# A change to a kernel

A Trainium2 kernel in raw Bass. Each change is traced through the code before it is run; then its result is given, and at the end why.

## The inputs

The reference program's inputs, by name, type and shape:

~~~text
L0_attn_h_t: float32 [1, 2048, 128]
L0_attn_W_DQ: float32 [128, 32]
L0_attn_b_DQ: float32 [32]
L0_attn_W_UQ: float32 [32, 1024]
L0_attn_b_UQ: float32 [1024]
L0_attn_W_DKV: float32 [128, 32]
L0_attn_b_DKV: float32 [32]
L0_attn_W_UK: float32 [32, 1024]
L0_attn_b_UK: float32 [1024]
L0_attn_W_UV: float32 [32, 1024]
L0_attn_b_UV: float32 [1024]
L0_attn_W_QR: float32 [32, 256]
L0_attn_b_QR: float32 [256]
L0_attn_W_KR: float32 [128, 32]
L0_attn_b_KR: float32 [32]
L0_attn_W_O: float32 [1024, 128]
L0_attn_b_O: float32 [128]
L0_ffn_gate_w: float32 [8, 128]
L0_ffn_down_w: float32 [8, 64, 128]
L0_ffn_down_b: float32 [8, 64]
L0_ffn_up_w: float32 [8, 128, 64]
L0_ffn_up_b: float32 [8, 128]
L1_attn_W_emb: float32 [2048, 128]
L1_attn_W_anchor: float32 [64, 64]
L1_attn_W_out: float32 [128, 1024]
L1_attn_b_out: float32 [128]
L1_ffn_w_gate: float32 [128, 8]
L1_ffn_w_g: float32 [8, 128, 176]
L1_ffn_w_u: float32 [8, 128, 176]
L1_ffn_w_d: float32 [8, 176, 128]
~~~

## The kernel

This version passes the check below. Parts that the changes do not touch are left out, as marked.

~~~python
from contextlib import ExitStack
import concourse.bass as bass
from concourse import mybir
ALU = mybir.AluOpType
ACT = mybir.ActivationFunctionType
AX = mybir.AxisListType
F32 = mybir.dt.float32
F32R = mybir.dt.float32r
U32 = mybir.dt.uint32
P = 128
BLK = 512
TPB = BLK // P
EPS = 1e-5
def build_kernel(nc, d, out):
    S, D = d["L0_attn_h_t"].shape[1:]
    NT = S // P
    NB = S // BLK
    C = d["L0_attn_W_DQ"].shape[1]
# ... lines 19 to 25 left out
    with ctx:
        def sb(name, shape, dt=F32):
            return ctx.enter_context(nc.sbuf_tensor(name, shape, dt))
        def sem(name):
            return ctx.enter_context(nc.semaphore(name))
        ps = ctx.enter_context(nc.psum_tensor("ps", [P, 8, BLK], F32))
        X = sb("X", [P, NT, D])
        ident = sb("ident", [P, P])
        ones_row = sb("ones_row", [1, P])
        mhalf = sb("mhalf", [P, TPB])
        E = d["L0_ffn_gate_w"].shape[0]
        BN = d["L0_ffn_down_w"].shape[1]
# ... lines 38 to 40 left out
        M1 = d["L1_ffn_w_g"].shape[2]
# ... lines 42 to 49 left out
        half_eye = sb("half_eye", [P, BN])
        iota8 = sb("iota8", [P, E])
# ... lines 52 to 58 left out
        g_bias = sb("g_bias", [P, D])
        spread = sb("spread", [P, E, M1], F32R)
# ... lines 61 to 70 left out
        hT = sb("hT", [P, NB, BLK])
        hn = sb("hn", [P, NT, D])
        prep = ExitStack()
        def sb(name, shape, dt=F32, stack=prep):
            return stack.enter_context(nc.sbuf_tensor(name, shape, dt))
        spread_f = sb("spread_f", [P, E, M1])
# ... lines 77 to 92 left out
        def sb(name, shape, dt=F32):
            return ctx.enter_context(nc.sbuf_tensor(name, shape, dt))
        anchors2 = sb("anchors2", [P, P])
# ... lines 96 to 118 left out
        def sb(name, shape, dt=F32, stack=attn):
            return stack.enter_context(nc.sbuf_tensor(name, shape, dt))
# ... lines 121 to 129 left out
        key = sb("key", [P, KBUF, S], F32R)
        q_rows = sb("q_rows", [P, NB, BLK], F32R)
        q_cols = sb("q_cols", [P, NB, BLK], F32R)
# ... lines 133 to 144 stand in the diff
        s_wT_ps, s_wT, s_place = sem("s_wT_ps"), sem("s_wT"), sem("s_place")
        s_a_ps, s_wah, s_wal, s_kb_ps, s_kb = sem("s_a_ps"), sem("s_wah"), sem("s_wal"), sem("s_kb_ps"), sem("s_kb")
        s_bias, s_bkm = sem("s_bias"), sem("s_bkm")
        s_kk_ps, s_cq_ps, s_val_ps = sem("s_kk_ps"), sem("s_cq_ps"), sem("s_val_ps")
        s_kkh, s_cqh, s_kk, s_cq, s_val, s_qcol = (sem(n) for n in ("s_kkh", "s_cqh", "s_kk", "s_cq", "s_val", "s_qcol"))
        s_g_ps, s_g, s_b_ps, s_gb, s_gbias = sem("s_g_ps"), sem("s_g"), sem("s_b_ps"), sem("s_gb"), sem("s_gbias")
        RING = NT
        CPB = NT // 2
        NBLK = H * NB
        NCHUNK = NBLK * CPB
        NG = P // C
        NW = NT // (2 * NG)
        VSUM = (2, 3)
        ADDS = NT - NG - len(VSUM)
# ... lines 159 to 165 stand in the diff
        den_sb = sb("den_sb", [P, BLK])
        den = sb("den", [P, 2, NG, TPB])
        mx = sb("mx", [P, 2, TPB, 4])
        u_sb = sb("u_sb", [P, 2, BLK])
        dsum = sb("dsum", [P, 2, TPB])
        rden = sb("rden", [P, 2, TPB])
        s_aside = sem("s_aside")
        s_kps, s_kh, s_key = sem("s_kps"), sem("s_kh"), sem("s_key")
        s_mps, s_mrd, s_sel = sem("s_mps"), sem("s_mrd"), sem("s_nmx")
        s_shift = sem("s_shift")
# ... lines 176 to 181 stand in the diff
        turn = 0
        for x in range(2 * LEAD):
            place_item(("rows", x), 3 + x % 4)
        for n in range(NBLK):
            todo = []
            for slot in range(CPB):
                lin = CPB * n + slot + LEAD
                if lin < NCHUNK:
                    todo += [("rows", 2 * lin), ("rows", 2 * lin + 1)]
                if slot == 0 and n + KLEAD < NBLK:
# ... lines 192 to 210 stand in the diff
            return late.enter_context(nc.sbuf_tensor(name, shape, dt))
        hT_hi = sb("hT_hi", [P, S], F32R)
        hT_lo = sb("hT_lo", [P, S], F32R)
        w_hi = [sb(f"w_hi{n}", [P, E * M1], F32R) for n in range(3)]
        with ExitStack() as over:
            w_lo = [over.enter_context(nc.sbuf_tensor(f"w_lo{n}", [P, E * M1], F32R)) for n in range(3)]
        w_raw = [sb(f"w_raw{n}", [P, E * M1]) for n in range(3)]
        cen = emb[:, :, :].rearrange("p (b t) d -> p b (t d)", b=2).rearrange("p b (h a) -> p b h a", a=A)
        prb_hT = hT[:, :, :].rearrange("p (b x) n -> p b (x n)", b=2).rearrange("p b (h a) -> p b h a", a=A)
# ... lines 220 to 235 left out
        def layernorm(tag, wait_x, whole, by_scalar=NB, signals=None, first=0):
            names = ("st", "mv", "ve", "rstd", "hn", "ps", "hT", "lo") + (("nmr", "hns") if by_scalar < NB else ())
            s = signals or {n: sem(f"s_{tag}_{n}") for n in names}
# ... lines 239 to 266 left out
            def norm(eng, b):
# ... lines 268 to 295 left out
        s_an_ps, s_an, s_up_ps, s_upx, s_wo_ps, s_wo = (sem(n) for n in ("s_an_ps", "s_an", "s_up_ps", "s_upx", "s_wo_ps", "s_wo"))
        s_wa_ps, s_wa2, s_wa_lo, s_wv_ps, s_wv = sem("s_wa_ps"), sem("s_wa2"), sem("s_wa_lo"), sem("s_wv_ps"), sem("s_wv")
        s_sumd, s_pool_ps, s_pooled, s_lg, s_gv, s_ge, s_oh = (sem(n) for n in ("s_sumd", "s_pool_ps", "s_pooled", "s_lg", "s_gv", "s_ge", "s_oh"))
# ... lines 299 to 332 left out
        ln0, ln0_stats, ln0_pool, ln0_norm, ln0_pe, ln0_act, _, _ = layernorm("ln0", lambda dve, b: dve.wait_ge(s_acc, NBLK - NB + b + 1), True, NB,
                                                                                   ln_signals, NB)
        ln1, ln1_stats, ln1_pool, ln1_norm, ln1_pe, ln1_act, ln1_lo, ln1_normed = layernorm("ln1", lambda dve, b: dve.wait_ge(s_x2, b + 1), False, 1)
        with nc.Block() as block:
            @block.sync
            def _(sp):
# ... lines 339 to 373 left out
                sp.dma_start(b_out[:, :], d["L1_attn_b_out"].rearrange("(a n) -> a n", a=1).to_broadcast([P, D])).then_inc(ld_l1a, 16)
                def denominators(n):
                    sp.wait_ge(s_densb, n + 1)
                    if n >= 2:
                        sp.wait_ge(s_rden, 2 * (n - 1))
                    with nc.allow_non_contiguous_dma("4 x 128 x 4 words"):
                        for g in range(NG):
                            sp.dma_start(den[:, n % 2, g, :], den_sb[C * g:C * g + 1, :].rearrange("a (p i) -> a p i", i=TPB)).then_inc(s_dend, 16)
                for n in range(NBLK):
                    k = n % NB
                    if n >= 2:
                        denominators(n - 2)
# ... lines 386 to 388 left out
                    else:
                        sp.wait_ge(s_sc, NT * (n - NB + 1))
                    with nc.allow_non_contiguous_dma("128 x 4 words into one row"):
# ... lines 392 to 398 stand in the diff
                                 d[f"L1_ffn_{name}"].rearrange("e d m -> d e m")).then_inc(ld_l1f, 16)
                sp.dma_start(w_raw[2][:, :].rearrange("p (c n) -> p c n", c=CH),
                             d["L1_ffn_w_d"].rearrange("e m d -> (e m) d").rearrange("(c p) d -> p c d", p=P)).then_inc(ld_l1f, 16)
                out_v = out.rearrange("a (t p) d -> p (a t) d", p=P)
                for b in range(NB):
                    sp.wait_ge(s_x4, b + 1)
                    sp.dma_start(out_v[:, TPB * b:TPB * (b + 1), :], X[:, TPB * b:TPB * (b + 1), :]).then_inc(s_out, 16)
                sp.wait_ge(s_out, 16 * NB)
            @block.scalar
            def _(act):
# ... lines 409 to 445 left out
                def queries_hi(b, bank):
                    act.wait_ge(s_cq_ps, b + 1)
                    act.activation(q_rows[:, b, :], ps[:, bank, :], ACT.Identity, bias=unit[:, B_CQM:B_CQM + 1],
                                   scale=unit[:, M_CQ:M_CQ + 1]).then_inc(s_cqh, 1)
                def absorbed_hi(m):
                    act.wait_ge(s_a_ps, m + 1)
                    act.copy(wa_hi[:, 4 * m:4 * (m + 1), :], ps[:, A_BANK[m], :].rearrange("p (h c) -> p h c", h=4)).then_inc(s_wah, 1)
                def folded():
                    for m in range(2):
                        act.wait_ge(s_g_ps, m + 1)
                        act.copy(proj[:, 4 * m:4 * (m + 1), :], ps[:, BANK["folded", m], :].rearrange("p (h n) -> p h n", h=4)).then_inc(s_g, 1)
                def keys_hi(e, bank):
# ... lines 458 to 461 left out
                    act.activation(key[:, h % KBUF, b * BLK:(b + 1) * BLK], ps[:, bank, :], ACT.Identity, bias=kcol_m[:, h:h + 1],
                                   scale=unit[:, M_KEY:M_KEY + 1]).then_inc(s_kh, 1)
                def sums(n):
                    act.wait_ge(s_pv, NW * (n + 1))
                    if n >= 2:
                        act.wait_ge(s_ops, n - 1)
                    act.copy(u_sb[:, n % 2, :].rearrange("r (i p) -> r i p", i=TPB),
                             ps[:, U, :].rearrange("r (p i) -> r i p", i=TPB)).then_inc(s_usb, 1)
                def sums_out(n):
# ... lines 471 to 477 stand in the diff
                    if g >= RING and t == 0:
                        act.wait_ge(s_pv, NW * (n - 1) + 1)
                        act.wait_ge(s_sum, ADDS * (n - 1) + 6)
                    elif g >= RING and t == NT // 2:
                        act.wait_ge(s_pv, NW * n)
                        act.wait_ge(s_sum, ADDS * n)
                    act.activation(prob[:, g % RING, :], ps[:, g % 3, :], ACT.Exp, scale=SCALE).then_inc(s_exp, 1)
# ... lines 485 to 502 left out
                latents_hi(3, 2)
                keys_hi(2, U)
                keys_hi(3, 0)
# ... lines 506 to 517 stand in the diff
                            if n < 2:
                                queries_hi(n + 2, BANK["queries", n + 2])
                        if t == 12 and n == 0:
                            folded()
                        exponential(n, t)
# ... lines 523 to 531 stand in the diff
                act.wait_ge(s_up_ps, 1)
                act.copy(up_x[:, :, :], ps[:, 7, :].rearrange("p (j n) -> p j n", j=E // 2)).then_inc(s_upx, 1)
                ln0_act(act, 2, 3)
                def anchors_hi(m):
                    act.wait_ge(s_wa_ps, m + 1)
                    act.copy(w_a_hi[:, m * BLK:(m + 1) * BLK], ps[:, 7 - 2 * m, :]).then_inc(s_wa2, 1)
# ... lines 538 to 546 left out
                for m in range(2):
                    act.wait_ge(s_wo_ps, m + 1)
                    act.copy(w_oT[:, 4 * m:4 * (m + 1), :], ps[:, 1 + m, :].rearrange("p (h n) -> p h n", h=4)).then_inc(s_wo, 1)
# ... lines 550 to 556 left out
                act.copy(sel_dT[:, :], ps[:, 3, 0:P]).then_inc(s_sdT, 1)
# ... lines 558 to 648 left out
            def _(pool):
                done = [0]
                def step(ins):
                    ins.then_inc(s_const, 1)
                    done[0] += 1
                    pool.wait_ge(s_const, done[0])
# ... lines 655 to 662 left out
                def one_at(c, r):
                    step(pool.affine_select(out=unit[:, c:c + 1], in_=unit[:, c:c + 1], compare_op=ALU.not_equal, fill=1.0, base=-r,
                                            pattern=[[0, 1]], channel_multiplier=1))
                step(pool.memset(ident[:, :], 0.0))
                step(pool.affine_select(out=ident[:, :], in_=ident[:, :], compare_op=ALU.not_equal, fill=1.0, base=0,
                                        pattern=[[-1, P]], channel_multiplier=1))
                step(pool.memset(mhalf[:, :], -0.5))
                step(pool.memset(place[:, :], 0.0))
                for x in range(3):
                    step(pool.affine_select(out=place[:, x * C:(x + 1) * C], in_=place[:, x * C:(x + 1) * C], compare_op=ALU.not_equal,
                                            fill=1.0, base=0, pattern=[[-1, C]], channel_multiplier=1))
                pool.affine_select(out=place[:, ONE0:ONE1], in_=place[:, ONE0:ONE1], compare_op=ALU.not_equal, fill=1.0, base=-C,
                                   pattern=[[0, 2]], channel_multiplier=1).then_inc(s_place, 1)
# ... lines 676 to 684 left out
                step(pool.memset(unit[2 * C:3 * C, M_CQ:M_CQ + 1], 1.0))
                step(pool.memset(unit[2 * C:P, M_KK:M_KK + 1], 1.0))
# ... lines 687 to 689 left out
                pool.wait_ge(ld_p, 16 * N_LD_P)
                pool.tensor_tensor(b_kk[:, 1:2], b_kk[:, 0:1], unit[:, M_KK:M_KK + 1], ALU.mult).then_inc(s_bkm, 1)
                pool.tensor_tensor(unit[:, B_CQM:B_CQM + 1], unit[:, B_CQ:B_CQ + 1], unit[:, M_CQ:M_CQ + 1], ALU.mult).then_inc(s_bias, 1)
# ... lines 693 to 741 stand in the diff
                        done += 1
                        pool.wait_ge(s_sum, done)
                    for x in (2, 3):
                        pool.wait_ge(s_exp, NT * n + NG * g + x + 1)
# ... lines 746 to 760 stand in the diff
                pool.tensor_copy(gate1_hi[:, :], gate1[:, :]).then_inc(s_g1, 1)
                pool.wait_ge(s_g1, 1)
                pool.tensor_tensor(gate1_lo[:, :], gate1[:, :], gate1_hi[:, :].bitcast(F32), ALU.subtract).then_inc(s_g1, 1)
                pool.wait_ge(s_b0, 1)
                pool.wait_ge(ln0["hn"], 2 * NT)
                for b in range(NB):
                    xb = X[:, TPB * b:TPB * (b + 1), :]
                    pool.tensor_tensor(xb, xb, bias0[:, :].unsqueeze(1).to_broadcast([P, TPB, D]), ALU.add).then_inc(s_xb, 1)
# ... lines 769 to 771 left out
                for t in range(NT + 1):
                    if t < NT - 1:
# ... lines 774 to 776 left out
                        pool.tensor_tensor(phalf[t % 2], prb[t % 3][:, :, 0:A // 2], prb[t % 3][:, :, A // 2:A], ALU.add).then_inc(s_half, 1)
                    if t >= 1:
# ... lines 779 to 782 left out
                        pool.tensor_tensor(nrm[u % 3][:, :, :], prb[u % 3],
                                           trec[:, u % 2, :].unsqueeze(2).to_broadcast([P, H1, A]), ALU.mult).then_inc(s_nr, 1)
                        if 4 <= u < 4 + NB:
                            b = u - 4
                            xb = X[:, TPB * b:TPB * (b + 1), :]
# ... lines 788 to 803 left out
            def _(dve):
                def norm_stats(b):
                    dve.wait_ge(ld_x[b], 16)
                    for i in range(TPB):
                        dve.bn_stats(stats[:, b % 2, i, :], X[:, TPB * b + i, :]).then_inc(s_st, 1)
# ... lines 809 to 811 left out
                def norm(b):
# ... lines 813 to 816 left out
                def latents_lo(b, bank):
                    cols = slice(b * BLK, (b + 1) * BLK)
                    dve.wait_ge(s_kkh, b + 1)
                    dve.scalar_tensor_tensor(out=kk[:, cols], in0=ps[:, bank, :], scalar=b_kk[:, 0:1], in1=kk[:, cols].bitcast(F32),
                                             op0=ALU.add, op1=ALU.subtract).then_inc(s_kk, 1)
                def queries_lo(b, bank):
                    dve.wait_ge(s_cqh, b + 1)
                    dve.scalar_tensor_tensor(out=q_rows[:, b, :], in0=ps[:, bank, :], scalar=unit[:, B_CQ:B_CQ + 1],
                                             in1=q_rows[:, b, :].bitcast(F32), op0=ALU.add, op1=ALU.subtract).then_inc(s_cq, 1)
                def absorbed_lo(m):
                    dve.wait_ge(s_wah, m + 1)
                    heads = slice(4 * m, 4 * (m + 1))
                    dve.tensor_tensor(wa_lo[:, heads, :], ps[:, A_BANK[m], :].rearrange("p (h c) -> p h c", h=4),
                                      wa_hi[:, heads, :].bitcast(F32), ALU.subtract).then_inc(s_wal, 1)
                def keys_lo(e, bank):
                    h, b = e // NB, e % NB
                    part_of = key[:, h % KBUF, b * BLK:(b + 1) * BLK]
                    dve.wait_ge(s_kh, e + 1)
                    dve.scalar_tensor_tensor(out=part_of, in0=ps[:, bank, :], scalar=kcol[:, h:h + 1], in1=part_of.bitcast(F32),
# ... lines 836 to 841 stand in the diff
                        dve.tensor_reduce(mx[:, n % 2, c % TPB, at:at + 1], ps[:, BANK["rows", 2 * lin + j], :], AX.X,
                                          ALU.max).then_inc(s_mrd, 1)
                def minus_max(n):
                    dve.wait_ge(s_mrd, 2 * CPB * (n + 1))
                    if n >= 2:
                        dve.wait_ge(s_shift, 16 * (n - 1))
                    dve.tensor_reduce(nmx[:, n % 2, :], mx[:, n % 2, :, :], AX.X, ALU.max, negate=True).then_inc(s_sel, 1)
                def begin_sum(n, g):
                    t = NT * n + NG * g
                    if n >= 2:
# ... lines 852 to 864 stand in the diff
                    dve.tensor_scalar(kcol[:, heads], ps[:, bank, KB_AT + 4 * m:KB_AT + 4 * (m + 1)], unit[:, E_SH:E_SH + 1], None,
                                      ALU.add).then_inc(s_kb, 1)
                    dve.wait_ge(s_kb, 2 * m + 1)
                    dve.tensor_scalar(kcol_m[:, heads], kcol[:, heads], unit[:, M_KEY:M_KEY + 1], None, ALU.mult).then_inc(s_kb, 1)
                def values():
# ... lines 870 to 881 stand in the diff
                    dve.wait_ge(s_rden, 2 * n + 2)
                    for i in range(TPB):
                        xt = X[:, TPB * k + i, :]
                        last = dve.scalar_tensor_tensor(out=xt, in0=ps[:, BANK["out", n], i * P:(i + 1) * P], scalar=rden[:, n % 2, i:i + 1], in1=xt,
                                                        op0=ALU.mult, op1=ALU.add)
                    last.then_inc(s_acc, 1)
# ... lines 888 to 912 left out
                keys_lo(2, U)
                keys_lo(3, 0)
                for lin in range(2, CPB):
                    chunk_max(lin)
                    if lin == 4:
                        dve.wait_ge(s_b_ps, 1)
# ... lines 919 to 927 stand in the diff
                    for slot in range(CPB):
                        lin = CPB * n + slot + LEAD
                        if lin < NCHUNK:
                            chunk_max(lin)
                        if slot == 1 and n + KLEAD < H * NB:
# ... lines 933 to 960 stand in the diff
                dve.tensor_reduce(hsum[:, NB:NB + 1], hsum[:, 0:NB - 1], AX.X, ALU.add).then_inc(s_pooled, 1)
                ln0_norm(dve, 3)
                dve.wait_ge(s_pool_ps, 1)
                dve.wait_ge(s_pooled, 1)
                dve.tensor_tensor(pooled[:, :], ps[:, 0, AT_POOL:AT_POOL + 1], hsum[:, NB:NB + 1], ALU.add).then_inc(s_pooled, 1)
                done = [0]
                def step(ins):
                    ins.then_inc(s_gv, 1)
                    done[0] += 1
                    dve.wait_ge(s_gv, done[0])
# ... lines 971 to 976 left out
                dve.tensor_tensor(g8[:, OH0:OH1 + 1, :], iota8[0:1, :].unsqueeze(1).to_broadcast([1, 2, E]),
                                  g8[:, IDX, 0:2].unsqueeze(2).to_broadcast([1, 2, E]), ALU.is_equal).then_inc(s_oh, 1)
                dve.wait_ge(s_oh_ps, 2)
                dve.tensor_tensor(sel[:, :, :, :].rearrange("p j k c -> p (j k) c"), half_eye[:, :].unsqueeze(1).to_broadcast([P, E, BN]),
                                  ps[:, 0, AT_OH:AT_OH + E].unsqueeze(2).to_broadcast([P, E, BN]), ALU.mult).then_inc(s_pick, 1)
# ... lines 982 to 995 left out
                def stream0(b):
                    dve.wait_ge(s_y0_ps, b + 1)
                    dve.wait_ge(s_xb, b + 1)
                    xb = X[:, TPB * b:TPB * (b + 1), :]
# ... lines 1000 to 1055 left out
                def stream(b):
                    dve.wait_ge(s_o1_ps, b + 1)
                    dve.wait_ge(s_xo, b + 1)
                    xb = X[:, TPB * b:TPB * (b + 1), :]
# ... lines 1060 to 1108 left out
                for n in range(NS):
# ... lines 1110 to 1135 left out
                    if n % CH == 8 and n > CH or n == NS - 1:
                        o = n // CH if n == NS - 1 else n // CH - 1
                        dve.wait_ge(s_yt_ps, o + 1)
                        xb = X[:, TPB * o:TPB * (o + 1), :]
                        dve.tensor_tensor(xb, ps[:, 7, :].rearrange("p (i n) -> p i n", i=TPB), xb, ALU.add).then_inc(s_x4, 1)
            @block.tensor
            def _(pe):
# ... lines 1143 to 1151 left out
                def spin(count, bank):
                    for _ in range(count):
                        pe.matmul(ps[:, bank, 0:P], ident[:, :], ident[:, :], start=True, stop=True)
                def latents(b, bank):
                    pe.matmul(ps[:, bank, :], w_kk[:, :], hT[:, b, :], start=True, stop=True).then_inc(s_kk_ps, 1)
                def queries(b, bank):
                    pe.matmul(ps[:, bank, :], w_cq[:, :], hT[:, b, :], start=True, stop=True).then_inc(s_cq_ps, 1)
                def values(t):
                    return pe.matmul(ps[:, U, t * C:(t + 1) * C], hT[:, t // TPB, t % TPB * P:(t % TPB + 1) * P], w_kk[:, 0:C],
                                     start=True, stop=True)
# ... lines 1162 to 1167 left out
                def key_biases(m, bank):
                    for h in range(4 * m, 4 * (m + 1)):
                        last = pe.matmul(ps[:, bank, KB_AT + h:KB_AT + h + 1], uqT[:, h, :], ukb[:, h:h + 1], start=True, stop=True)
                    last.then_inc(s_kb_ps, 1)
# ... lines 1172 to 1185 left out
                def half_rows(lin, j):
# ... lines 1187 to 1191 left out
                    if h == 0 and c == 0 and j == 0:
                        pe.wait_ge(s_cq, k + 1)
                    c0 = (2 * half + j) * BLK
                    pe.matmul(ps[:, BANK["rows", 2 * lin + j], :], q_rows[:, k, i * P:(i + 1) * P], key[:, h % KBUF, c0:c0 + BLK],
                              start=True, stop=True).then_inc(s_mps, 1)
                def rows(lin):
                    half_rows(lin, 0)
                    half_rows(lin, 1)
                def scores(n, t):
# ... lines 1201 to 1203 left out
                    if g >= 3:
                        pe.wait_ge(s_exp, g - 2)
                    pe.matmul(ps[:, g % 3, :], key[:, n // NB % KBUF, t * P:(t + 1) * P], q_cols[:, n % NB, :],
                              start=True, stop=True).then_inc(s_sc, 1)
                def bank_read(item):
                    kind, x = BEFORE[item]
                    if kind == "rows":
                        pe.wait_ge(s_mrd, x + 1)
                    elif kind == "keys":
                        pe.wait_ge(s_key, x + 1)
                    elif kind == "queries":
# ... lines 1215 to 1220 stand in the diff
                        pe.wait_ge(s_acc, x + 1)
                def output(n):
                    bank_read(("out", n))
                    pe.wait_ge(s_usb, n + 1)
                    if n == 0:
                        pe.wait_ge(s_g, 2)
                    for i in range(TPB):
                        last = pe.matmul(ps[:, BANK["out", n], i * P:(i + 1) * P], u_sb[:, n % 2, i * P:(i + 1) * P], proj[:, n // NB, :],
                                         start=True, stop=True)
                    last.then_inc(s_ops, 1)
                def weighted(n, w):
                    if w == 0 and n >= 1:
# ... lines 1233 to 1254 stand in the diff
                pe.wait_ge(ld_k, 16 * N_LD_K)
                pe.wait_ge(s_zero, 2)
                pe.wait_ge(s_hT, 1)
# ... lines 1258 to 1272 left out
                pe.wait_ge(s_wal, 1)
                pe.wait_ge(s_kk, 1)
                pe.wait_ge(s_cq, 1)
# ... lines 1276 to 1295 left out
                rows(3)
                for h in range(H):
                    last = pe.matmul(ps[0:1, 1, 0:D], uvT[:, h, C:C1], w_o[:, h, :], start=(h == 0), stop=(h == H - 1))
                last.then_inc(s_b_ps, 1)
                chunks_read(3)
                rows(4)
                chunks_read(4)
                rows(5)
# ... lines 1304 to 1323 stand in the diff
                        scores(n, 2 * slot)
                        if lin < NCHUNK:
                            bank_read(("rows", 2 * lin))
                            half_rows(lin, 0)
                        scores(n, 2 * slot + 1)
                        if lin < NCHUNK:
                            bank_read(("rows", 2 * lin + 1))
                            half_rows(lin, 1)
                        if slot == 0 and n + KLEAD < H * NB:
                            bank_read(("keys", n + KLEAD))
                            keys(n + KLEAD, BANK["keys", n + KLEAD])
# ... lines 1335 to 1374 stand in the diff
                last.then_inc(s_up_ps, 1)
                pe.wait_ge(ln0["hT"], NB + 1)
                ln0_pe(pe, 2, 3)
                for m in range(2):
                    for q in range(4):
                        hp = 4 * m + q
                        last = pe.transpose(ps[:, 1 + m, q * P:(q + 1) * P], w_out[:, hp * P:(hp + 1) * P], ident[:, :])
                    last.then_inc(s_wo_ps, 1)
                def anchor_weights(m):
                    if m == 0:
                        pe.wait_ge(s_upx, 1)
                    else:
                        pe.wait_ge(s_acc, NBLK)
# ... lines 1388 to 1656 left out
def kernel(**inputs):
# ... lines 1658 to 1668 left out
    for i, (shape, dtype) in enumerate(_OUTS):
        dt = _mybir.dt.from_np(_np.dtype(dtype))
        outs.append(nc.dram_tensor(f"out_{i}_dram", shape, dt, kind="ExternalOutput").ap())
# ... lines 1672 to 1675 left out
~~~

## The check

Each version is built for the chip and then run in the instruction-level simulator with its race detector on. The run must end, and the outputs must be finite and agree with the reference within bounds. A version can fail by a data race, a semaphore race, a deadlock, NaN or inf, wrong values, a read of memory that it has not written, or a refusal by the build. The simulator fills memory that was never written with NaN and refuses most reads of bytes that still belong to an earlier tile.

## Change 1, to the kernel above

~~~diff
--- before.py
+++ after.py
@@ -133,12 +133,13 @@
         val = sb("val", [P, NT, C])
         proj = sb("proj", [P, H, D])
         ones_v = sb("ones_v", [P, C])
+        mean_v = sb("mean_v", [P, 1])
         nmx = sb("nmx", [P, 2, TPB], F32R)
         E_SH, E_ONE, M_KEY, M_CQ, M_KK, B_CQ, B_CQM = range(7)
         ld_x = [sem(f"ld_x{b}") for b in range(NB)]
         ld_k, ld_p, ld_u, ld_q, ld_w = sem("ld_k"), sem("ld_p"), sem("ld_u"), sem("ld_q"), sem("ld_w")
         N_LD_K, N_LD_P, N_LD_U, N_LD_Q, N_LD_W = 3, 7, 4, 4, 5
-        N_ONES, N_CONST = 16, 17
+        N_ONES, N_CONST = 16, 18
         s_const, s_zero, s_unit = sem("s_const"), sem("s_zero"), sem("s_unit")
         s_st, s_mv, s_ve, s_rstd, s_hn = sem("s_st"), sem("s_mv"), sem("s_ve"), sem("s_rstd"), sem("s_hn")
         s_hT_ps, s_hT = sem("s_hT_ps"), sem("s_hT")
@@ -159,7 +160,7 @@
         LEAD = CPB + 2
         KLEAD = NB
         U = 7
-        A_BANK = (4, U)
+        A_BANK = (4, 2)
         KB_AT = H * C1
         prob = sb("prob", [P, RING, BLK])
         part = sb("part", [P, 2, NG, BLK])
@@ -176,6 +177,7 @@
         s_sc, s_exp, s_pv, s_sum = sem("s_sc"), sem("s_exp"), sem("s_pv"), sem("s_sum")
         s_usb, s_ops, s_rden, s_acc = sem("s_usb"), sem("s_ops"), sem("s_rden"), sem("s_acc")
         s_ones, s_densb, s_dend = sem("s_ones"), sem("s_densb"), sem("s_dend")
+        s_den_ps = sem("s_den_ps")
         BANK, BEFORE, holds = {}, {}, {}
         def place_item(item, bank):
             BANK[item], BEFORE[item], holds[bank] = bank, holds.get(bank), item
@@ -192,19 +194,18 @@
                     todo += [("keys", n + KLEAD)] + ([("queries", n + 2)] if n < 2 else [])
                 if slot == 5 and n == 0:
                     todo += [("folded", 0), ("folded", 1)]
-                if slot == 3 and 1 <= n < NBLK - 1:
+                if slot == 3 and 2 <= n < NBLK - 1:
+                    todo.append(("out", n - 2))
+                if slot == 4 and 1 <= n < NBLK - 1:
                     todo.append(("sums", n - 1))
-                if slot == 7 and 1 <= n < NBLK - 1:
+                if slot == 7 and n == NBLK - 2:
                     todo.append(("out", n - 1))
             for item in todo:
                 place_item(item, 3 + turn % 4)
                 turn += 1
-        for item, bank in ((("norm", 0), 3), (("sums", NBLK - 2), 6), (("norm", 1), 4), (("out", NBLK - 2), 5),
-                           (("sums", NBLK - 1), 6), (("out", NBLK - 1), 5)):
+        for item, bank in ((("sums", NBLK - 1), 6), (("norm", 0), 3), (("sums", NBLK - 2), 5), (("out", NBLK - 2), 5), (("norm", 1), 4),
+                           (("out", NBLK - 1), 5)):
             place_item(item, bank)
-        LAST_SUMS = 7
-        def added(n):
-            return ADDS if n < NBLK - 1 else ADDS - 5
         attn.close()
         late = ctx.enter_context(ExitStack())
         def sb(name, shape, dt=F32):
@@ -392,7 +393,6 @@
                         sp.dma_start(q_cols[SH:SH + 1, k, :].bitcast(F32).rearrange("a (p i) -> a p i", i=TPB),
                                      nmx[:, n % 2, :].bitcast(F32)).then_inc(s_shift, 16)
                 denominators(NBLK - 2)
-                denominators(NBLK - 1)
                 sp.wait_ge(s_acc, NBLK)
                 for n, name in enumerate(("w_g", "w_u")):
                     sp.dma_start(w_raw[n][:, :].rearrange("p (e m) -> p e m", e=E),
@@ -471,7 +471,11 @@
                     act.wait_ge(s_ones, n + 1)
                     if n >= 1:
                         act.wait_ge(s_dend, 16 * NG * n)
-                    act.copy(den_sb[:, :], ps[:, BANK["sums", n], :]).then_inc(s_densb, 1)
+                    if n < NBLK - 1:
+                        act.copy(den_sb[:, :], ps[:, BANK["sums", n], :]).then_inc(s_densb, 1)
+                    else:
+                        act.copy(den_sb[:, :].rearrange("r (i p) -> r i p", i=TPB),
+                                 ps[:, BANK["sums", n], :].rearrange("r (p i) -> r i p", i=TPB)).then_inc(s_densb, 1)
                 def exponential(n, t):
                     g = NT * n + t
                     act.wait_ge(s_sc, g + 1)
@@ -506,12 +510,12 @@
                 act.wait_ge(s_b_ps, 2)
                 act.copy(g_bias[:, :], ps[:, 1, 0:D]).then_inc(s_gbias, 1)
                 absorbed_hi(1)
-                queries_hi(1, 2)
+                queries_hi(1, 0)
                 for n in range(NBLK):
                     for t in range(NT):
                         if t == 4 and n >= 1:
                             sums(n - 1)
-                        if t == 8 and n >= 1:
+                        if t == (10 if n < NBLK - 1 else 8) and n >= 1:
                             sums_out(n - 1)
                         if t == 2 and n + KLEAD < H * NB:
                             keys_hi(n + KLEAD, BANK["keys", n + KLEAD])
@@ -523,9 +527,10 @@
                         if n == NBLK - 1 and t == 8:
                             ln0_act(act, 0, 3)
                 ln0_act(act, 1, 4)
+                sums_out(NBLK - 1)
                 sums(NBLK - 1)
-                sums_out(NBLK - 1)
                 act.wait_ge(s_an_ps, 1)
+                act.wait_ge(s_aside, NB + 1)
                 act.copy(anchors2[0:A, 0:A], ps[0:A, 0, 0:A]).then_inc(s_an, 1)
                 act.copy(anchors2[A:P, A:P], ps[0:A, 0, 0:A]).then_inc(s_an, 1)
                 act.activation(gate0T[:, :], ps[:, 0, AT_GATE:AT_GATE + E], ACT.Copy, scale=1.0 / S).then_inc(s_an, 1)
@@ -693,49 +698,41 @@
                 rstd_of(3)
                 step(pool.memset(ones_row[:, :], 1.0))
                 step(pool.memset(ones_v[:, :], 1.0))
+                step(pool.memset(mean_v[:, :], 1.0 / C))
                 assert done[0] == N_CONST
                 def columns(b):
                     pool.wait_ge(s_cq, b + 1)
                     pool.tensor_copy(q_cols[:, b, :].rearrange("r (p i) -> r i p", i=TPB),
                                      q_rows[:, b, :].bitcast(F32).rearrange("r (i p) -> r i p", i=TPB)).then_inc(s_qcol, 1)
                     pool.wait_ge(s_qcol, b + 1)
-                columns(0)
-                columns(1)
                 def add_bias(b):
                     pool.wait_ge(s_gbias, 1)
                     xb = X[:, TPB * b:TPB * (b + 1), :]
-                    return pool.tensor_tensor(xb, xb, g_bias[:, :].unsqueeze(1).to_broadcast([P, TPB, D]), ALU.add)
+                    pool.tensor_tensor(xb, xb, g_bias[:, :].unsqueeze(1).to_broadcast([P, TPB, D]), ALU.add).then_inc(s_aside, 1)
                 def spread_row(r, rows):
                     v = spread_f[r:r + rows, :, :]
-                    return pool.affine_select(out=v, in_=v, compare_op=ALU.is_equal, fill=0.0, base=0,
-                                              pattern=[[-1, E], [0, M1]], channel_multiplier=1)
-                def aside(n):
-                    if n < NB:
-                        ins = add_bias(n)
-                    elif n == NB:
-                        ins = pool.memset(spread_f[:, :, :], 1.0)
-                    elif n == NB + 1:
-                        ins = spread_row(0, 32)
-                    elif n == NB + 2:
-                        ins = spread_row(32, E)
-                    elif n == NB + 3:
-                        ins = pool.tensor_copy(spread[:, :, :], spread_f[:, :, :])
-                    elif n == NB + 4:
-                        ins = pool.tensor_tensor(half_eye[:, :], ident[:, 0:BN], ident[:, BN:P], ALU.add)
-                    elif n == NB + 5:
-                        ins = pool.iota(iota8[:, :], [[1, E]], base=0, channel_multiplier=0, allow_small_or_imprecise_dtypes=True)
-                    else:
-                        ins = pool.memset(anchors2[:, :], 0.0)
-                    ins.then_inc(s_aside, 1)
-                    pool.wait_ge(s_aside, n + 1)
+                    step(pool.affine_select(out=v, in_=v, compare_op=ALU.is_equal, fill=0.0, base=0,
+                                            pattern=[[-1, E], [0, M1]], channel_multiplier=1))
+                columns(0)
+                step(pool.memset(spread_f[:, :, :], 1.0))
+                spread_row(0, 32)
+                spread_row(32, E)
+                step(pool.tensor_copy(spread[:, :, :], spread_f[:, :, :]))
+                step(pool.tensor_tensor(half_eye[:, :], ident[:, 0:BN], ident[:, BN:P], ALU.add))
+                step(pool.iota(iota8[:, :], [[1, E]], base=0, channel_multiplier=0, allow_small_or_imprecise_dtypes=True))
+                add_bias(0)
+                add_bias(1)
+                columns(1)
+                add_bias(2)
+                add_bias(3)
                 def sums(n, g):
                     total = part[:, n % 2, g, :]
                     p = [prob[:, (NT * n + t) % RING, :] for t in range(NG * g, NG * (g + 1))]
-                    done = ADDS * n + (3 * g - sum(x < g for x in VSUM) if n < NBLK - 1 or g == 0 else 3)
+                    done = ADDS * n + 3 * g - sum(x < g for x in VSUM)
                     if n >= 2 and g == 0:
                         pool.wait_ge(s_ones, n - 1)
                     if g in VSUM:
-                        pool.wait_ge(s_sumd, len(VSUM) * n + (VSUM.index(g) + 1 if n < NBLK - 1 else 4))
+                        pool.wait_ge(s_sumd, len(VSUM) * n + VSUM.index(g) + 1)
                     else:
                         pool.wait_ge(s_exp, NT * n + NG * g + 2)
                         pool.tensor_tensor(total, p[0], p[1], ALU.add).then_inc(s_sum, 1)
@@ -746,15 +743,14 @@
                         pool.tensor_tensor(total, total, p[x], ALU.add).then_inc(s_sum, 1)
                         done += 1
                         pool.wait_ge(s_sum, done)
-                for n in range(NBLK):
-                    for g in range(NG) if n < NBLK - 1 else (0, VSUM[0]):
+                for n in range(NBLK - 1):
+                    for g in range(NG):
                         sums(n, g)
-                        if n >= NBLK - 2 and g == 0:
-                            ln0_pool(pool, n - (NBLK - 2))
-                        if g == 0 and n < 2 * NB + 3:
-                            aside(n)
-                            if n < 2:
-                                columns(n + 2)
+                        if g == 0 and n < 2:
+                            columns(n + 2)
+                        if n == NBLK - 2 and g >= 2:
+                            ln0_pool(pool, g - 2)
+                pool.memset(anchors2[:, :], 0.0).then_inc(s_aside, 1)
                 ln0_pool(pool, 2)
                 ln0_pool(pool, 3)
                 pool.wait_ge(ld_l0, 16 * N_LD_L0)
@@ -836,6 +832,12 @@
                                              op0=ALU.add, op1=ALU.subtract).then_inc(s_key, 1)
                 def chunk_max(lin):
                     n, c = lin // CPB, lin % CPB
+                    if lin < LEAD:
+                        at = 2 * (c // TPB)
+                        dve.wait_ge(s_mps, 2 * lin + 2)
+                        dve.tensor_reduce(mx[:, n % 2, c % TPB, at:at + 2], ps[:, BANK["rows", 2 * lin]:BANK["rows", 2 * lin] + 2, :], AX.X,
+                                          ALU.max).then_inc(s_mrd, 2)
+                        return
                     for j in range(2):
                         at = 2 * (c // TPB) + j
                         dve.wait_ge(s_mps, 2 * lin + j + 1)
@@ -852,13 +854,6 @@
                         dve.wait_ge(s_ones, n - 1)
                     dve.wait_ge(s_exp, t + 2)
                     dve.tensor_tensor(part[:, n % 2, g, :], prob[:, t % RING, :], prob[:, (t + 1) % RING, :], ALU.add).then_inc(s_sumd, 1)
-                def end_sum(n, g, done):
-                    t = NT * n + NG * g
-                    total = part[:, n % 2, g, :]
-                    for x in (2, 3):
-                        dve.wait_ge(s_exp, t + x + 1)
-                        dve.wait_ge(s_sumd, done + x - 2)
-                        dve.tensor_tensor(total, total, prob[:, (t + x) % RING, :], ALU.add).then_inc(s_sumd, 1)
                 def key_biases(m, bank):
                     heads = slice(4 * m, 4 * (m + 1))
                     dve.wait_ge(s_kb_ps, m + 1)
@@ -870,12 +865,17 @@
                     dve.wait_ge(s_val_ps, 1)
                     dve.tensor_tensor(val[:, :, :], ps[:, U, :].rearrange("p (t c) -> p t c", c=C),
                                       b_v[:, :].unsqueeze(1).to_broadcast([P, NT, C]), ALU.add).then_inc(s_val, 1)
+                def denominators(n):
+                    if n < NBLK - 1:
+                        dve.wait_ge(s_dend, 16 * NG * (n + 1))
+                        dve.tensor_reduce(dsum[:, n % 2, :], den[:, n % 2, :, :].rearrange("p g i -> p i g"), AX.X, ALU.add).then_inc(s_rden, 1)
+                        dve.wait_ge(s_rden, 2 * n + 1)
+                        dve.reciprocal(rden[:, n % 2, :], dsum[:, n % 2, :]).then_inc(s_rden, 1)
+                    else:
+                        dve.wait_ge(s_den_ps, 1)
+                        dve.reciprocal(rden[:, n % 2, :], ps[:, BANK["sums", n], 0:TPB]).then_inc(s_rden, 2)
                 def accumulate(n):
                     k = n % NB
-                    dve.wait_ge(s_dend, 16 * NG * (n + 1))
-                    dve.tensor_reduce(dsum[:, n % 2, :], den[:, n % 2, :, :].rearrange("p g i -> p i g"), AX.X, ALU.add).then_inc(s_rden, 1)
-                    dve.wait_ge(s_rden, 2 * n + 1)
-                    dve.reciprocal(rden[:, n % 2, :], dsum[:, n % 2, :]).then_inc(s_rden, 1)
                     dve.wait_ge(s_ops, n + 1)
                     if n < NB:
                         dve.wait_ge(s_aside, k + 1)
@@ -919,9 +919,9 @@
                         dve.wait_ge(ld_w, 16 * N_LD_W)
                         dve.tensor_tensor(g_b[:, :], ps[0:1, 1, 0:D], b_o[:, :], ALU.add).then_inc(s_gb, 1)
                 minus_max(0)
-                queries_lo(1, 2)
+                queries_lo(1, 0)
                 absorbed_lo(1)
-                key_biases(1, 0)
+                key_biases(1, 1)
                 for lin in range(CPB, LEAD):
                     chunk_max(lin)
                 for n in range(NBLK):
@@ -933,28 +933,33 @@
                             keys_lo(n + KLEAD, BANK["keys", n + KLEAD])
                             if n < 2:
                                 queries_lo(n + 2, BANK["queries", n + 2])
-                        if slot == 4 and n == 0:
+                        if slot == 1 and 2 <= n < NBLK - 1:
+                            denominators(n - 2)
+                        if slot == 2 and n == 0:
                             values()
-                        if slot == 2 and n == NBLK - 2:
-                            ln0_norm(dve, 0)
-                        elif slot == 3 and n == NBLK - 1:
-                            ln0_norm(dve, 1)
-                        elif slot == 4 and n == NBLK - 1:
-                            begin_sum(n, 1)
-                            end_sum(n, 1, len(VSUM) * n + 1)
-                        if slot == 5:
-                            if n + 1 < NBLK:
-                                minus_max(n + 1)
+                        if slot == 3 and 2 <= n < NBLK - 1:
+                            accumulate(n - 2)
+                        if slot == 5 and n < NBLK - 1:
+                            minus_max(n + 1)
                             begin_sum(n, VSUM[0])
-                        if slot == 7:
+                        if slot == 6 and n < NBLK - 1:
                             begin_sum(n, VSUM[1])
-                            if n == NBLK - 1:
-                                end_sum(n, VSUM[1], len(VSUM) * n + 5)
-                            if n >= 1:
+                        if n == NBLK - 2 and slot == 7:
+                            ln0_stats(dve, 0)
+                            denominators(n - 1)
+                            accumulate(n - 1)
+                            ln0_stats(dve, 1)
+                        if n == NBLK - 1:
+                            if slot == 0:
+                                ln0_norm(dve, 0)
+                            elif slot == 3:
+                                ln0_norm(dve, 1)
+                            elif slot == 7:
+                                denominators(n - 1)
                                 accumulate(n - 1)
-                            if n >= NBLK - 3:
-                                ln0_stats(dve, n - (NBLK - 3))
+                                ln0_stats(dve, 2)
                 ln0_norm(dve, 2)
+                denominators(NBLK - 1)
                 accumulate(NBLK - 1)
                 ln0_stats(dve, 3)
                 dve.wait_ge(ln0["hT"], NB + 3)
@@ -1215,6 +1220,8 @@
                         pe.wait_ge(s_cq, x + 1)
                     elif kind == "folded":
                         pe.wait_ge(s_g, x + 1)
+                    elif kind == "norm":
+                        pe.wait_ge(ln0["hT"], NB + x + 1)
                     elif kind == "sums":
                         pe.wait_ge(s_densb, x + 1)
                     elif kind == "out":
@@ -1233,22 +1240,37 @@
                         pe.wait_ge(s_usb, n)
                     if w == 0 and n == 0:
                         pe.wait_ge(s_val, 1)
-                    tiles = range(2 * NG * w, 2 * NG * (w + 1))
+                    weigh(n, range(2 * NG * w, 2 * NG * (w + 1)))
+                def weigh(n, tiles):
                     pe.wait_ge(s_exp, NT * n + tiles[-1] + 1)
                     for t in tiles:
                         x = t % NG
                         last = pe.matmul(ps[C * x:C * (x + 1), U, :], val[:, t, :], prob[:, (NT * n + t) % RING, :], start=(t < NG), stop=(t >= NT - NG))
-                    last.then_inc(s_pv, 1)
+                    if tiles[-1] % (2 * NG) == 2 * NG - 1:
+                        last.then_inc(s_pv, 1)
                 def totals(n):
                     if n == 0:
                         pe.wait_ge(s_const, N_CONST)
                     bank_read(("sums", n))
-                    pe.wait_ge(s_sum, ADDS * n + added(n))
-                    if n == NBLK - 1:
-                        pe.wait_ge(s_sumd, len(VSUM) * n + LAST_SUMS)
+                    pe.wait_ge(s_sum, ADDS * (n + 1))
                     for g in range(NG):
                         last = pe.matmul(ps[C * g:C * (g + 1), BANK["sums", n], :], ones_v[:, :], part[:, n % 2, g, :], start=True, stop=True)
                     last.then_inc(s_ones, 1)
+                def last_totals(g):
+                    n = NBLK - 1
+                    if g == 0:
+                        bank_read(("sums", n))
+                    pe.wait_ge(s_exp, NT * n + NG * (g + 1))
+                    for x in range(NG):
+                        last = pe.matmul(ps[C * x:C * (x + 1), BANK["sums", n], :], ones_v[:, :], prob[:, (NT * n + NG * g + x) % RING, :],
+                                         start=(g == 0), stop=(g == NG - 1))
+                    if g == NG - 1:
+                        last.then_inc(s_ones, 1)
+                def last_denominators():
+                    pe.wait_ge(s_densb, NBLK)
+                    for i in range(TPB):
+                        last = pe.matmul(ps[:, BANK["sums", NBLK - 1], i:i + 1], den_sb[:, i * P:(i + 1) * P], mean_v[:, :], start=True, stop=True)
+                    last.then_inc(s_den_ps, 1)
                 pe.wait_ge(s_const, 2)
                 spin(14, U)
                 rows_T(0)
@@ -1304,20 +1326,25 @@
                 absorbed(1)
                 chunks_read(5)
                 rows(6)
-                key_biases(1, 0)
                 pe.wait_ge(s_gb, 1)
+                key_biases(1, 1)
                 pe.wait_ge(s_const, N_ONES)
                 pe.matmul(ps[:, 1, 0:D], ones_row[:, :], g_b[:, :], start=True, stop=True).then_inc(s_b_ps, 1)
                 chunks_read(6)
                 rows(7)
-                queries(1, 2)
+                queries(1, 0)
+                for t in range(2 * TPB):
+                    values(t)
                 chunks_read(7)
                 rows(8)
                 chunks_read(8)
                 rows(9)
+                for t in range(2 * TPB, 3 * TPB):
+                    values(t)
                 pe.wait_ge(s_kb, 3)
                 pe.wait_ge(s_gbias, 1)
-                spin(4, 1)
+                pe.wait_ge(s_cq, 2)
+                pe.wait_ge(s_wal, 2)
                 for n in range(NBLK):
                     for slot in range(CPB):
                         lin = CPB * n + slot + LEAD
@@ -1335,40 +1362,47 @@
                             if n < 2:
                                 bank_read(("queries", n + 2))
                                 queries(n + 2, BANK["queries", n + 2])
-                        if 1 <= slot <= 4 and n == 0:
-                            if slot == 1:
-                                pe.wait_ge(s_wal, 2)
-                            for t in range(TPB * (slot - 1), TPB * slot):
+                        if slot == 1 and n == 0:
+                            for t in range(3 * TPB, NT):
                                 last = values(t)
-                            if slot == 4:
-                                last.then_inc(s_val_ps, 1)
+                            last.then_inc(s_val_ps, 1)
                         if slot == 5 and n == 0:
                             bank_read(("folded", 0))
                             bank_read(("folded", 1))
                             folded()
                         if slot == 6:
                             weighted(n, 0)
-                        if n >= 1:
-                            if slot == 1:
-                                weighted(n - 1, 1)
+                        if slot == 1 and n >= 1:
+                            weighted(n - 1, 1)
+                        if slot == 3 and 2 <= n < NBLK - 1:
+                            output(n - 2)
+                        if slot == 4 and 1 <= n < NBLK - 1:
+                            totals(n - 1)
+                        if slot == 7 and n == NBLK - 2:
+                            output(n - 1)
+                        if n == NBLK - 1:
+                            if slot == 2:
+                                last_totals(0)
+                                bank_read(("norm", 0))
+                                ln0_pe(pe, 0, 3)
                             elif slot == 3:
                                 totals(n - 1)
+                            elif slot == 4:
+                                last_totals(1)
                             elif slot == 7:
                                 output(n - 1)
-                        if n == NBLK - 1 and slot == 2:
-                            bank_read(("norm", 0))
-                            ln0_pe(pe, 0, 3)
-                        if n == NBLK - 1 and slot == 7:
-                            bank_read(("norm", 1))
-                            ln0_pe(pe, 1, 4)
-                weighted(NBLK - 1, 1)
-                totals(NBLK - 1)
+                                last_totals(2)
+                                bank_read(("norm", 1))
+                                ln0_pe(pe, 1, 4)
+                                weigh(n, range(2 * NG, 3 * NG))
+                last_totals(3)
+                weigh(NBLK - 1, range(3 * NG, NT))
                 pe.wait_ge(s_exp, NT * NBLK)
                 pe.wait_ge(ld_l1a, 16 * N_LD_L1A)
                 pe.wait_ge(ld_l0, 16 * N_LD_L0)
                 pe.transpose(ps[0:A, 0, 0:A], anchor[:, :], ident[0:A, 0:A])
                 pe.transpose(ps[:, 0, AT_GATE:AT_GATE + E], gate0[:, :], ident[0:E, 0:E]).then_inc(s_an_ps, 1)
-                pe.wait_ge(s_acc, NBLK - 1)
+                last_denominators()
                 output(NBLK - 1)
                 for j in range(E // 2):
                     last = pe.transpose(ps[:, 7, j * P:(j + 1) * P], up0[:, 2 * j:2 * (j + 1), :].rearrange("p e c -> p (e c)"), ident[:, :])
~~~

### Trace

1. Hunks in order.
 - New `mean_v`, `N_CONST` 18.
 - `A_BANK` (4, 2).
 - New `s_den_ps`.
 - Placement: `out(n-2)` at slot 3, `sums(n-1)` at slot 4, `out(29)` at slot 7, new tail list; `added` and `LAST_SUMS` go.
 - sync: `denominators(NBLK-1)` goes.
 - scalar: a permuted copy for the last sums; `queries_hi(1, 0)`; `sums_out` at t 10; tail order; wait on `s_aside` NB+1.
 - gpsimd: constants and bias adds before the loop, loop over NBLK-1, anchors2 memset after it.
 - vector: two-bank `chunk_max`, `end_sum` gone, `denominators` split off, a new slot plan.
 - tensor: `norm` in `bank_read`, `weigh`, `last_totals`, `last_denominators`, banks 0, 1, 2 and 7 before the loop, a new slot plan.

2. Sizes. VSUM with four groups and `ln0_*` indices to 3 give NB=4, NT=16, CPB=8, LEAD=10; C=32, NG=4, NW=2, ADDS=10. H is 8 (heads in two sets of four), so NBLK=32 and NCHUNK=256.

3. Constants. `ones_row` is step 16, `ones_v` 17, `mean_v` 18; the assert follows, and `totals(0)` waits 18. Later `step` calls only raise `s_const`. The tensor engine reads `mean_v` after the wait in `totals(0)`, so it is written first.

4. Bank 1 before the loop. The tensor engine waits `s_gb`, writes `key_biases(1, 1)`, then writes `ps[:, 1, 0:D]`, which scalar copies into `g_bias`. Can vector read the biases in bank 1 during that write or copy? Vector runs `queries_lo(1, 0)` first, which waits `s_cqh` 2. Scalar raises that after the `g_bias` copy, which itself waited `s_b_ps` 2. ScalarE is strict FIFO by the Trainium skill's PSUM page, so both accesses precede the read. The second matmul's start flag clears bits, not data, and its columns are 0:D, below `KB_AT`.

5. Banks 0, 2 and 7. `queries(1, 0)` follows `keys_lo(3, 0)`: vector does that before chunk 2, and `chunks_read(6)` is past it as far as its name shows (body left out). `absorbed(1)` in bank 2 likewise follows the latents. Bank 7 held `keys(2, U)`, read before chunk 2. Before scores enter banks 0, 1 and 2, the tensor queue waits `s_cq` 2, `s_kb` 3, `s_gbias` 1 and `s_wal` 2. All readers are covered. Values 0-7, 8-11 and 12-15 make sixteen; the last raises `s_val_ps` at slot 1, vector reads at slot 2, and `weighted(0, 0)` waits `s_val`.

6. Two-bank maximum. For lin 0, banks 3 and 4; lin 1, 5 and 6; lin 9 (x=18), 5 and 6. Always adjacent. Output `at:at+2` has two elements: c=0 gives 0:2, c=4 gives 2:4. It waits 2·lin+2 and adds 2, so sixteen after eight chunks as `minus_max(0)` asks. One read over several PSUM banks is allowed by the advanced details page. An increment of 2 is odd beside the usual 1; no printed line forbids it.

7. gpsimd before the loop. `add_bias(0)` waits `s_gbias`, which follows the vector work at lin 4, hence after the first norms read X. Vector's `accumulate` waits `s_aside` k+1 for n<4. Each spread step waits on itself, so cores that share data are ordered. `s_aside` now ends at 5; printed waits ask at most 5. Unseen lines cannot be judged. `spread_f` is written earlier than before; its neighbours in `prep` are unprinted.

8. Middle block n=10. sync iteration 10 runs `denominators(8)`: `s_densb` 9 comes from scalar block 9, t 10; `s_rden` 14 from vector block 8, slot 1. Vector block 10, slot 1 waits `s_dend` 64·9, which that iteration supplies. Slot 3: `output(8)` then `accumulate(8)`. Slot 4: `totals(9)` needs `s_sum` 100. Scalar at t 10 waits `s_ones` 10 and copies. The bank of `sums(9)` is next wanted four items on, in the second half of slot 6. Does scores 13 before it wait on something behind the copy? It needs exponential 10, after the copy, whose inputs are already issued. No cycle. `out(8)` is freed by `accumulate(8)` before slot 5.

9. Block 30. `out(28)` slot 3; `out(29)` slot 7. Vector slot 7: `ln0_stats(0)` needs `s_acc` 29, met at slot 3. `denominators(29)` needs sync iteration 31, which waits `s_densb` 30 and `s_rden` 56, both earlier. gpsimd runs `ln0_pool(0)` before `sums(30, 3)`: does vector's stats need that sum? No; the sum gates `totals(30)` and exponential 8 of block 31, both later. `ln0_pool(1)` needs `accumulate(29)`, which needs only output 29.

10. Block 31 on the tensor queue. Slot 2: `last_totals(0)` in bank 6 and norm 0 in bank 3. Slot 3: `totals(30)` in bank 5, needing 310 sums. Slot 7: `output(30)` waits `s_densb` 31, raised by scalar at t 8. `last_totals` opens four groups in four quadrants of bank 6; a start flag clears only its own quadrant, and no other write enters bank 6 until the end. `weigh` over 8-11 raises nothing (11%8=3); 12-15 raises `s_pv` to 64, which `sums(31)` awaits.

11. Ring safety with gpsimd and vector no longer summing block 31: no later exponential overwrites those slots, and exponential 0 and 8 of block 31 ask 306 and 310, which 31 blocks supply. `s_sumd` gets two per block and is asked for no more.

12. Last denominators. Bank 6 row x·32+r holds the sum over tiles t%4=x. Scalar reorders columns to (i p); `den_sb` was released by `s_dend` 64·31, sent by sync's `denominators(30)`. The matmul of 128 columns against 1/32 gives the sum of the four quadrants at partition p, column i, the same query order as `u_sb`. `s_densb` 32 orders the rewrite of bank 6 after scalar's read. Vector waits `s_den_ps` and adds 2, reaching 64, the value `accumulate(31)` asks. Reciprocal from PSUM to SBUF is legal, one PSUM input.

13. Tail waits. The tensor engine's removed `s_acc` 31 wait returns through `bank_read(("out", 31))`, whose predecessor is `out(30)`. Bank 7 transposes follow `s_usb` 32. Scalar goes `ln0_act(1, 4)`, `sums_out(31)`, `sums(31)`, then `s_an_ps`; nothing it needs sits behind it. The anchors2 memset is ordered by `s_aside` 5.

14. Weighing: no printed count, bank order or layout breaks. The riskiest new access is vector's read of the biases in bank 1, closed by `dve.wait_ge(s_cqh, b + 1)` in `queries_lo`. What remains is unseen: waits on `s_aside` and what shares memory with `spread_f`. The forecast is a pass.

Verdict before the run: it passes the check (chance of passing: 79 in 100).

### Result

The version passed the check. It also gave the right result on a Trainium2 chip.

## Why change 1 passed

A near version failed with a data race:

~~~text
RaceCondition: Single-core race (core 0)
WRITE(anchors2) without proper synchronization with prior op WRITE(anchors2) which is Pool instruction #364, but this WRITE is only synchronized with Pool instructions through #363.
Prior Instruction I-3569 :  PL Memset out=[dt.float32@anchors2_set:[[128, 128], [1, 128]]] mode=Const constant=0  update:S[s_aside]++1
Current Instruction I-1846 : ACT TensorCopy wait:S[s_an_ps]>=1 out=[dt.float32@anchors2_set:[[128, 64], [1, 64]]] in=[dt.float32@ps_set:[[4096, 64], [1, 64]]]  update:S[s_an]++1
~~~

From that version to this one:

~~~diff
--- before.py
+++ after.py
@@ -531,4 +531,5 @@
                 sums(NBLK - 1)
                 act.wait_ge(s_an_ps, 1)
+                act.wait_ge(s_aside, NB + 1)
                 act.copy(anchors2[0:A, 0:A], ps[0:A, 0, 0:A]).then_inc(s_an, 1)
                 act.copy(anchors2[A:P, A:P], ps[0:A, 0, 0:A]).then_inc(s_an, 1)
~~~

The easiest place to break is `anchors2`. The pass moves `pool.memset(anchors2[:, :], 0.0)` from the old `aside` chain, where it ran in block 10, to a place after all the sums. Scalar then writes two diagonal blocks into the same buffer; a late memset could erase them.

Before the change, Pool waited `s_aside` 11 after the memset and later raised `s_sum`, which scalar awaited in `exponential`. That chain ordered the two writes. In the new place no later sum follows, and the near version's scalar copy waited only `s_an_ps`, raised by the tensor engine.

Its message names exactly this pair: Pool memset #364, with scalar ordered only through #363, likely the end of `ln0_pool(1)`.

The added `act.wait_ge(s_aside, NB + 1)` closes it. Four `add_bias` calls and the memset raise `s_aside` five times, so the value 5 includes the memset. The rule comes from the message and, in the Trainium skill's overview, from engines synchronizing only through semaphores. The other risks also close: bank 1 is read after `s_cqh` 2, and the last denominators use `s_densb` 32 and `s_den_ps`. The chip gave the right result for this version; no chip result is given for the near version.

The trace in hindsight. The deciding steps are 7 and 13: step 7 counts `s_aside` to 5, and step 13 ties the memset to that wait. Step 13 does so in one clause and does not say that the old `s_sum` chain was lost. Step 14 ranked the bank 1 read as riskiest, while the near version failed at `anchors2`. One clause is too narrow: step 9 says that `accumulate(29)` needs only output 29, but it also waits `s_rden` 60, which the `denominators(29)` of the same step supplies, so the conclusion of step 9 stands. Steps 5 and 7 left `chunks_read`, the absorbed bank's earlier use and the neighbours of `spread_f` to unprinted lines; the pass settles those for the simulator, and the increment of 2 in step 6 too.

To carry over. When an initializing write moves to the end of its engine's work, look for the later increment that used to carry its order to the other writer, and check that the new wait's count includes the moved instruction.
